# A change to a kernel

A Trainium2 kernel in Tile. Each change is traced through the code before it is run; then its result is given, and at the end why.

## The kernel

This version passes the check below.

~~~python
from contextlib import ExitStack
import concourse.bass as bass
import concourse.tile as tile
from concourse import mybir
from concourse.bass import ds, ts
from concourse.masks import make_causal_mask, make_identity
from concourse._compat import with_exitstack
F32 = mybir.dt.float32
BF16 = mybir.dt.bfloat16
I32 = mybir.dt.int32
AF = mybir.ActivationFunctionType
ALU = mybir.AluOpType
AX = mybir.AxisListType
ET = mybir.EngineType
PSUM = bass.MemoryType.PSUM
DRAM = bass.MemoryType.DRAM
P = 128
NEG = -1.0e30
BIG = 3.4e38
EPS = 1e-05
HD = 16
TOP_K = 6
NOWHERE = 1 << 20
GROUPS = (2, 4, 2)
SWAP = [(i + HD) % 32 for i in range(32)]
@with_exitstack
def attn_moe_postln_kernel(
    ctx: ExitStack,
    tc: tile.TileContext,
    x: bass.AP,
    w_qkv: bass.AP,
    w_out: bass.AP,
    gate_w: bass.AP,
    gate_b: bass.AP,
    w1: bass.AP,
    w3: bass.AP,
    w2: bass.AP,
    b1: bass.AP,
    b3: bass.AP,
    b2: bass.AP,
    out: bass.AP,
):
    nc = tc.nc
    B, S, D = x.shape
    NT = S // P
    ND = D // P
    E = gate_w.shape[1]
    EH = w1.shape[1] // (E + 2)
    HC = EH // 2
    HR = E * EH
    HS = 2 * EH
    WE = 2 * 2 * EH + 2 * D
    NH = (HR + HS + P - 1) // P
    NHS = NH - HR // P
    assert D == 2 * P and S == 512 and HR % P == 0 and sum(GROUPS) == B
    def rows(j):
        return min(P, HS - j * P)
    const = ctx.enter_context(tc.tile_pool(name="const", bufs=1))
    one = ctx.enter_context(tc.tile_pool(name="one", bufs=1))
    two = ctx.enter_context(tc.tile_pool(name="two", bufs=2))
    three = ctx.enter_context(tc.tile_pool(name="three", bufs=3))
    four = ctx.enter_context(tc.tile_pool(name="four", bufs=4))
    eight = ctx.enter_context(tc.tile_pool(name="eight", bufs=8))
    ten = ctx.enter_context(tc.tile_pool(name="ten", bufs=8))
    dram = ctx.enter_context(tc.tile_pool(name="dram", bufs=1, space=DRAM))
    ps_s = ctx.enter_context(tc.tile_pool(name="ps_s", bufs=4, space=PSUM))
    ps_o = ctx.enter_context(tc.tile_pool(name="ps_o", bufs=1, space=PSUM))
    ps = ctx.enter_context(tc.tile_pool(name="ps", bufs=3, space=PSUM))
    xts = {}
    def load_x(b):
        t = two.tile([P, NT, E + D], F32, tag="x", name=f"x_{b}")
        nc.sync.dma_start(out=t[:, :, E:], in_=x[b].rearrange("(t p) d -> p t d", p=P))
        xts[b] = t
    load_x(0)
    wqkv_sb = const.tile([P, ND, 3 * D], F32, name="wqkv_sb")
    nc.scalar.dma_start(out=wqkv_sb, in_=w_qkv.rearrange("(c p) n -> p c n", p=P))
    wout_sb = const.tile([P, ND, D], F32, name="wout_sb")
    nc.sync.dma_start(out=wout_sb, in_=w_out.rearrange("(c p) n -> p c n", p=P))
    gw_sb = const.tile([P, ND, E], F32, name="gw_sb")
    nc.sync.dma_start(out=gw_sb, in_=gate_w.rearrange("(c p) n -> p c n", p=P))
    gb_sb = const.tile([P, E], F32, name="gb_sb")
    nc.sync.dma_start(out=gb_sb, in_=gate_b.partition_broadcast(P))
    b1_sb = const.tile([P, NH], F32, name="b1_sb")
    nc.sync.dma_start(out=b1_sb, in_=b1)
    b3_sb = const.tile([P, NH], F32, name="b3_sb")
    nc.sync.dma_start(out=b3_sb, in_=b3)
    b2_sb = const.tile([P, D], F32, name="b2_sb")
    nc.gpsimd.memset(b2_sb, 0.0)
    nc.sync.dma_start(out=b2_sb[: E + 1, :], in_=b2)
    ws13_sb = const.tile([P, ND, 2 * HS], F32, name="ws13_sb")
    for i, w in enumerate((w1, w3)):
        nc.sync.dma_start(
            out=ws13_sb[:, :, ts(i, HS)], in_=w[:, HR:].rearrange("(c p) n -> p c n", p=P)
        )
    ws2_sb = const.tile([P, NHS, D], F32, name="ws2_sb")
    for j in range(NHS):
        r0 = HR + j * P
        nc.sync.dma_start(out=ws2_sb[: rows(j), j, :], in_=w2[r0 : r0 + rows(j), :])
    load_x(1)
    we_sb = const.tile([P, E * WE], F32, name="we_sb")
    wev = we_sb.rearrange("p (e n) -> p e n", e=E)
    for c in range(ND):
        for i, w in enumerate((w1, w3)):
            nc.sync.dma_start(
                out=wev[:, :, (2 * c + i) * EH : (2 * c + i + 1) * EH],
                in_=w[ts(c, P), :HR].rearrange("p (e n) -> p e n", e=E),
            )
    for c in range(2):
        nc.sync.dma_start(
            out=wev[:HC, :, 4 * EH + c * D : 4 * EH + (c + 1) * D],
            in_=w2[:HR, :].rearrange("(e c p) d -> c p e d", c=2, p=HC)[c],
        )
    ident = const.tile([P, P], F32, name="ident")
    make_identity(nc, ident)
    none = const.tile([P, E + S], F32, name="none")
    mask = none[:, E:]
    nc.gpsimd.memset(mask[:, : S - P], 0.0)
    nc.vector.memset(none[:, :E].bitcast(I32), NOWHERE)
    make_causal_mask(nc, mask[:, S - P :], NEG)
    par = const.tile([P, 2], F32, name="par")
    nc.vector.tensor_reduce(
        par, ident.rearrange("p (g s i) -> p s g i", s=2, i=HD), AX.XY, ALU.add
    )
    lower = const.tile([P, E, E], F32, name="lower")
    nc.gpsimd.memset(lower, 1.0)
    nc.gpsimd.affine_select(
        out=lower,
        in_=lower,
        pattern=[[1, E], [-1, E]],
        compare_op=ALU.is_gt,
        fill=0.0,
        base=0,
        channel_multiplier=0,
    )
    ones = const.tile([P, P], F32, name="ones")
    nc.gpsimd.memset(ones, 1.0)
    before = const.tile([P, P], F32, name="before")
    nc.gpsimd.affine_select(
        out=before,
        in_=ones,
        pattern=[[1, P]],
        compare_op=ALU.is_gt,
        fill=0.0,
        base=0,
        channel_multiplier=-1,
    )
    kio = const.tile([P, TOP_K], F32, name="kio")
    nc.gpsimd.iota(
        kio, [[1, TOP_K]], base=0, channel_multiplier=0, allow_small_or_imprecise_dtypes=True
    )
    eio = const.tile([P, E], F32, name="eio")
    nc.gpsimd.iota(
        eio, [[1, E]], base=0, channel_multiplier=0, allow_small_or_imprecise_dtypes=True
    )
    pio = const.tile([P, 1], F32, name="pio")
    nc.gpsimd.iota(
        pio, [[0, 1]], base=0, channel_multiplier=1, allow_small_or_imprecise_dtypes=True
    )
    pio6 = const.tile([P, 1], F32, name="pio6")
    nc.gpsimd.iota(
        pio6, [[0, 1]], base=0, channel_multiplier=TOP_K, allow_small_or_imprecise_dtypes=True
    )
    tio = const.tile([P, NT * max(GROUPS)], F32, name="tio")
    nc.gpsimd.iota(
        tio,
        [[P, NT * max(GROUPS)]],
        base=0,
        channel_multiplier=0,
        allow_small_or_imprecise_dtypes=True,
    )
    nhalf = const.tile([P, 1], F32, name="nhalf")
    nc.gpsimd.memset(nhalf, -0.5)
    hbs1 = const.tile([P, NHS], F32, name="hbs1")
    nc.vector.tensor_scalar_mul(hbs1, b1_sb[:, HR // P :], 0.5)
    bs3_sb = b3_sb[:, HR // P :]
    v2 = const.tile([P, NT, 8, 3, HD], F32, name="v2")
    nc.gpsimd.memset(v2, 1.0)
    cT = const.tile([P, S], F32, name="cT")
    bparts = const.tile([P, 2 * EH], BF16, name="bparts")
    nc.gpsimd.memset(bparts, 0.0)
    flats = dram.tile([2, HR], F32, tag="flats", name="flats")
    def split_biases():
        for i, b_sb in enumerate((b1_sb, b3_sb)):
            pt = ps.tile([HR // P, P], F32, tag="ps", name=f"bt_{i}")
            nc.tensor.transpose(pt, b_sb[:, : HR // P], ident)
            bt = two.tile([HR // P, P], F32, tag="xgT", name=f"bts_{i}")
            nc.vector.tensor_copy(bt, pt)
            nc.sync.dma_start(out=flats[i].rearrange("(j p) -> j p", p=P), in_=bt)
        rest = ten.tile([E, 2, EH], F32, tag="eT", name="rest")
        nc.sync.dma_start(out=rest, in_=flats.rearrange("i (e n) -> e i n", e=E))
        for k in range(3):
            part = three.tile([E, 2, EH], BF16, tag="h", name=f"part_{k}")
            nc.vector.tensor_copy(part, rest)
            if k < 2:
                nc.vector.tensor_sub(rest, rest, part)
            nc.sync.dma_start(
                out=bparts[k * E : (k + 1) * E, :], in_=part.rearrange("e i n -> e (i n)")
            )
    ep = const.tile([P, 1], F32, name="ep")
    ge = const.tile([P, 1], F32, name="ge")
    nc.vector.tensor_copy(ep, pio)
    for k in (1, 2):
        nc.vector.tensor_scalar(ge, pio, k * E - 0.5, -float(E), ALU.is_gt, ALU.mult)
        nc.vector.tensor_add(ep, ep, ge)
    def layernorm(xt, nm):
        st = four.tile([P, nc.vector.BN_STATS_DIM], F32, tag="st", name=f"st_{nm}")
        nc.vector.bn_stats(st, xt)
        mv = four.tile([P, nc.vector.BN_AGGR_DIM], F32, tag="mv", name=f"mv_{nm}")
        nc.vector.bn_aggr(mv, st)
        rstd = four.tile([P, 1], F32, tag="rstd", name=f"rstd_{nm}")
        nc.vector.tensor_scalar_add(mv[:, 1:2], mv[:, 1:2], EPS)
        nc.gpsimd.tensor_tensor(rstd, mv[:, 1:2], nhalf, ALU.pow)
        nc.vector.tensor_scalar(xt, xt, mv[:, 0:1], rstd, ALU.subtract, ALU.mult)
    class Group:
        pass
    groups, group_of = [], {}
    for g, n in enumerate(GROUPS):
        o = Group()
        o.g = g
        o.batches = list(range(sum(GROUPS[:g]), sum(GROUPS[: g + 1])))
        o.cap = n * S + P
        o.tiles = n * S * TOP_K // P + E
        assert o.tiles <= P
        o.xs = dram.tile([(E * o.cap) + E * P, E + D], F32, tag=f"xs{g}", name=f"xs_{g}")
        o.ys = dram.tile([n * S * TOP_K, D], F32, tag=f"ys{g}", name=f"ys_{g}")
        o.acc = dram.tile([n * S, D], F32, tag=f"acc{g}", name=f"acc_{g}")
        o.count = None
        o.scatters = []
        groups.append(o)
        for b in o.batches:
            group_of[b] = o
    x1Ts, kept = {}, {}
    clock = {"now": 0}
    due = {}
    def later(n, fn):
        due.setdefault(clock["now"] + n, []).append(fn)
    vals = []
    for i in range(2):
        t = const.tile([P, 3, E], F32, tag=f"vals{i}", name=f"vals{i}")
        nc.gpsimd.tensor_copy(t[:, 1, :], eio)
        vals.append(t)
    cw = const.tile([P, P], F32, name="cw")
    nc.gpsimd.memset(cw, 0.0)
    nc.gpsimd.memset(cw[:, E : E + 1], 1.0)
    def attention(b):
        grp = group_of[b]
        st = {}
        def transpose_x():
            xT = st["xT"] = one.tile([P, ND, S], F32, tag="xT", name=f"xT_{b}")
            for c in range(ND):
                tp = ps.tile([P, S], F32, tag="ps", name=f"xp_{b}_{c}")
                for t in range(NT):
                    nc.tensor.transpose(tp[:, ts(t, P)], xts[b][:, t, E + c * P : E + (c + 1) * P], ident)
                nc.scalar.copy(xT[:, c, :], tp)
        def project_qk(m):
            xT = st["xT"]
            if m == 0:
                st["qT"] = one.tile([P, ND, 2, S], F32, tag="qT", name=f"qT_{b}")
                st["kT"] = one.tile([P, ND, S], F32, tag="kT", name=f"kT_{b}")
            qT, kT = st["qT"], st["kT"]
            for w in range(2):
                pr = ps.tile([P, S], F32, tag="ps", name=f"qk_{b}_{m}_{w}")
                for c in range(ND):
                    nc.tensor.matmul(
                        pr,
                        lhsT=wqkv_sb[:, c, w * D + m * P : w * D + (m + 1) * P],
                        rhs=xT[:, c, :],
                        start=(c == 0),
                        stop=(c == ND - 1),
                    )
                if w == 0:
                    nc.scalar.mul(qT[:, m, 0, :], pr, par[:, 0:1])
                    nc.vector.tensor_scalar_mul(qT[:, m, 1, :], pr, par[:, 1:2])
                else:
                    nc.scalar.copy(kT[:, m, :], pr)
        def project_v():
            xT = st["xT"]
            for t in range(NT):
                pv = ps.tile([P, D], F32, tag="ps", name=f"v_{b}_{t}")
                for c in range(ND):
                    nc.tensor.matmul(
                        pv,
                        lhsT=xT[:, c, ts(t, P)],
                        rhs=wqkv_sb[:, c, 2 * D : 3 * D],
                        start=(c == 0),
                        stop=(c == ND - 1),
                    )
                (nc.scalar.copy if t % 2 else nc.vector.tensor_copy)(
                    v2[:, t, :, ::2, :], pv.rearrange("p (g s i) -> p g s i", s=2, i=HD)
                )
        def scores(q, m, s):
            n = (q + 1) * P
            qT, kT = st["qT"], st["kT"]
            es = []
            nb = four.tile([P, 4], F32, tag="nb", name=f"nb_{b}_{q}_{m}_{s}")
            scs = []
            for r in range(4):
                sc = ps_s.tile([P, S], F32, tag="sc", name=f"sc_{b}_{q}_{m}_{s}_{r}")
                nc.tensor.matmul(
                    sc[:, :n],
                    lhsT=qT[ts(r, 32), m, s, ts(q, P)],
                    rhs=kT[ts(r, 32), m, :n],
                    start=True,
                    stop=True,
                )
                scs.append(sc)
            for r in range(4):
                e = eight.tile([P, S], F32, tag="e", name=f"e_{b}_{q}_{m}_{s}_{r}")
                nc.vector.tensor_tensor_reduce(
                    out=e[:, :n],
                    in0=scs[r][:, :n],
                    in1=mask[:, S - n :],
                    scale=-0.25,
                    scalar=BIG,
                    op0=ALU.add,
                    op1=ALU.min,
                    accum_out=nb[:, r : r + 1],
                )
                nc.gpsimd.tensor_scalar(
                    e[:, :n], e[:, :n], -1.0, nb[:, r : r + 1], ALU.mult, ALU.add
                )
                es.append(e)
            return es
        def turn_weights(q, m, s, es):
            eTs = []
            for k in range(q + 1):
                tp = ps.tile([P, S], F32, tag="ps", name=f"tp_{b}_{q}_{m}_{s}_{k}")
                for r in range(4):
                    nc.tensor.transpose(tp[:, ts(r, P)], es[r][:, ts(k, P)], ident)
                eT = ten.tile([P, S], F32, tag="eT", name=f"eT_{b}_{q}_{m}_{s}_{k}")
                nc.scalar.activation(eT, tp, AF.Exp)
                eTs.append(eT)
            return eTs
        def weighted_v(q, m, s, eTs, po):
            for k in range(q + 1):
                for r in range(4):
                    nc.tensor.matmul(
                        po[ts(r, 32), m, s, :],
                        lhsT=v2[:, k, 4 * m + r, s : s + 2, :].rearrange("p h i -> p (h i)"),
                        rhs=eTs[k][:, ts(r, P)],
                        start=(k == 0),
                        stop=(k == q),
                    )
        def normalize(q, m, po, aT):
            nm = f"{b}_{q}_{m}"
            po = po[:, m]
            t = []
            for i in range(2):
                a = two.tile([P, P], F32, tag=f"t{i}", name=f"t{i}_{nm}")
                nc.scalar.mul(a, po[:, i, :], par[:, 1:2])
                t.append(a)
            den = two.tile([P, P], F32, tag="den", name=f"den_{nm}")
            nc.vector.scalar_tensor_tensor(
                t[0], po[:, 1, :], par[:, 0:1], t[0], ALU.mult, ALU.add
            )
            nc.vector.stream_shuffle(den, t[0], SWAP)
            nc.vector.reciprocal(den, den)
            nc.vector.scalar_tensor_tensor(
                t[1], po[:, 0, :], par[:, 0:1], t[1], ALU.mult, ALU.add
            )
            nc.vector.tensor_mul(aT[:, m, :], t[1], den)
        def finish_tokens(t, aT):
            pr = ps.tile([P, D], F32, tag="ps", name=f"pr_{b}_{t}")
            for c in range(ND):
                nc.tensor.matmul(
                    pr,
                    lhsT=aT[:, c, :],
                    rhs=wout_sb[:, c, :],
                    start=(c == 0),
                    stop=(c == ND - 1),
                )
            xt = xts[b]
            nc.vector.tensor_add(xt[:, t, E:], pr, xt[:, t, E:])
            layernorm(xt[:, t, E:], f"a_{b}_{t}")
        def transpose_tokens(t):
            tp = ps.tile([P, ND, P], F32, tag="ps", name=f"x1p_{b}_{t}")
            for c in range(ND):
                nc.tensor.transpose(tp[:, c, :], xts[b][:, t, E + c * P : E + (c + 1) * P], ident)
            if t == 0:
                x1Ts[b] = one.tile([P, ND, S], F32, tag="x1T", name=f"x1T_{b}")
            nc.scalar.copy(x1Ts[b][:, :, ts(t, P)], tp)
        def gate(t):
            pl = ps.tile([P, E], F32, tag="ps", name=f"pl_{b}_{t}")
            for c in range(ND):
                nc.tensor.matmul(
                    pl,
                    lhsT=x1Ts[b][:, c, ts(t, P)],
                    rhs=gw_sb[:, c, :],
                    start=(c == 0),
                    stop=(c == ND - 1),
                )
            nm = f"{b}_{t}"
            shp = [P, E]
            nmx = two.tile([P, 1], F32, tag="nmx", name=f"nmx_{nm}")
            nc.vector.tensor_reduce(nmx, pl, AX.X, ALU.max, negate=True)
            ex = two.tile(shp, F32, tag="ex", name=f"ex_{nm}")
            sm = two.tile([P, 1], F32, tag="sm", name=f"sm_{nm}")
            nc.scalar.activation(ex, pl, AF.Exp, bias=nmx[:, 0:1], accum_out=sm[:, 0:1])
            nc.vector.reciprocal(sm, sm)
            v = vals[t % 2]
            pb = v[:, 2, :]
            nc.vector.tensor_scalar_mul(pb, ex, sm[:, 0:1])
            bi = two.tile(shp, F32, tag="bi", name=f"bi_{nm}")
            nc.vector.tensor_add(bi, pb, gb_sb)
            shp2 = [P, E, E]
            bj = bi.unsqueeze(1).to_broadcast(shp2)
            bii = bi.unsqueeze(2).to_broadcast(shp2)
            gt = one.tile(shp2, F32, tag="ohc", name=f"gt_{nm}")
            eq = one.tile(shp2, F32, tag="all3", name=f"eq_{nm}")
            nc.vector.tensor_tensor(gt, bj, bii, ALU.is_gt)
            nc.vector.tensor_tensor(eq, bj, bii, ALU.is_equal)
            nc.gpsimd.tensor_mul(eq, eq, lower)
            nc.gpsimd.tensor_add(gt, gt, eq)
            rank = two.tile(shp, F32, tag="rank", name=f"rank_{nm}")
            nc.vector.tensor_reduce(rank, gt, AX.X, ALU.add)
            sel = two.tile(shp, F32, tag="sel", name=f"sel_{nm}")
            nc.vector.tensor_scalar(sel, rank, TOP_K - 0.5, None, ALU.is_lt)
            nc.vector.tensor_mul(cw[:, :E], sel, pb)
            st["gate", t] = rank, sel
        def place(t):
            nm = f"{b}_{t}"
            rank, sel = st.pop(("gate", t))
            v = vals[t % 2]
            cnt = ps.tile([P, 2, E], F32, tag="ps", name=f"cnt_{nm}")
            for i, w in enumerate((before, ones)):
                nc.tensor.matmul(cnt[:, i, :], lhsT=w, rhs=sel, start=True, stop=True)
            pc = ps.tile([P, P], F32, tag="ps", name=f"pc_{nm}")
            nc.tensor.transpose(pc, cw, ident)
            nc.scalar.copy(cT[:, ts(t, P)], pc)
            run = four.tile([P, E], F32, tag="run", name=f"run_{nm}")
            if grp.count is None:
                nc.vector.tensor_copy(v[:, 0, :], cnt[:, 0, :])
                nc.vector.tensor_copy(run, cnt[:, 1, :])
            else:
                nc.vector.tensor_add(v[:, 0, :], cnt[:, 0, :], grp.count)
                nc.vector.tensor_add(run, cnt[:, 1, :], grp.count)
            grp.count = run
            first = ((b - grp.batches[0]) * S + t * P) * TOP_K
            nc.vector.tensor_scalar(
                xts[b][:, t, :E].bitcast(I32), rank, pio6[:, 0:1], float(first), ALU.add, ALU.add
            )
            oh = two.tile([P, TOP_K, E], F32, tag="oh", name=f"oh_{nm}")
            nc.vector.tensor_tensor(
                oh,
                rank.unsqueeze(1).to_broadcast([P, TOP_K, E]),
                kio.unsqueeze(2).to_broadcast([P, TOP_K, E]),
                ALU.is_equal,
            )
            shp3 = [P, TOP_K, 3, E]
            all3 = one.tile(shp3, F32, tag="all3", name=f"all3_{nm}")
            nc.gpsimd.tensor_mul(
                all3, oh.unsqueeze(2).to_broadcast(shp3), v.unsqueeze(1).to_broadcast(shp3)
            )
            kp = two.tile([P, 3, TOP_K], F32, tag="kp", name=f"kp_{nm}")
            nc.vector.tensor_reduce(kp.rearrange("p i k -> p k i"), all3, AX.X, ALU.add)
            if t == 0:
                kept[b] = eight.tile([P, NT, TOP_K], F32, tag="kept", name=f"kept_{b}")
            nc.vector.tensor_copy(kept[b][:, t], kp[:, 2])
            idi = two.tile([P, TOP_K], I32, tag="idi", name=f"idi_{nm}")
            nc.vector.scalar_tensor_tensor(
                idi, kp[:, 1], float(grp.cap), kp[:, 0], ALU.mult, ALU.add
            )
            st["idi", t] = idi
        def send(t, k0):
            idi = st["idi", t]
            for k in (k0, k0 + 1):
                d = nc.gpsimd.indirect_dma_start(
                    out=grp.xs,
                    out_offset=bass.IndirectOffsetOnAxis(ap=idi[:, k : k + 1], axis=0),
                    in_=xts[b][:, t, :],
                    in_offset=None,
                )
                key = f"scatter_{grp.g}"
                tc.declare_no_dep(
                    d.ins, group=key, reason="scatters of a group write disjoint slots"
                )
                tc.add_to_no_dep_group(key, d.ins)
        steps = [(q, m, s) for q in range(NT) for m in range(ND) for s in range(2)]
        done = {}
        def front(i):
            if i < len(steps):
                done[i] = scores(*steps[i])
            if 1 <= i <= len(steps):
                done[i - 1] = turn_weights(*steps[i - 1], done[i - 1])
        def back(i):
            if not 0 <= i - 2 < len(steps):
                return
            q, m, s = steps[i - 2]
            if (m, s) == (0, 0):
                done["po"] = ps_o.tile([P, ND, 2, P], F32, tag="po", name=f"po_{b}_{q}")
                done["aT"] = one.tile([P, ND, P], F32, tag="aT", name=f"aT_{b}_{q}")
            weighted_v(q, m, s, done.pop(i - 2), done["po"])
            if s == 1:
                normalize(q, m, done["po"], done["aT"])
            if (m, s) == (ND - 1, 1):
                aT = done["aT"]
                later(2, lambda: finish_tokens(q, aT))
                later(4, lambda: transpose_tokens(q))
                later(5, lambda: gate(q))
                later(7, lambda: place(q))
                for i in range(3):
                    later(8 + i, lambda i=i: send(q, 2 * i))
        first = [transpose_x, lambda: project_qk(0), lambda: project_qk(1), project_v]
        units = [
            (lambda i=i: front(i), lambda i=i: back(i)) for i in range(len(steps) + 2)
        ]
        return first, units
    def shared_units(b):
        grp = group_of[b]
        hs = {}
        def hidden(j):
            n, x1T = rows(j), x1Ts[b]
            pa = ps.tile([P, S], F32, tag="ps", name=f"pa_{b}_{j}")
            pb = ps.tile([P, S], F32, tag="ps", name=f"pb_{b}_{j}")
            for i, acc in enumerate((pa, pb)):
                for c in range(ND):
                    nc.tensor.matmul(
                        acc[:n, :],
                        lhsT=ws13_sb[:, c, i * HS + j * P : i * HS + j * P + n],
                        rhs=x1T[:, c, :],
                        start=(c == 0),
                        stop=(c == ND - 1),
                    )
            ha = ten.tile([P, S], F32, tag="eT", name=f"sha_{b}_{j}")
            nc.scalar.activation(
                ha[:n, :], pa[:n, :], AF.Identity, bias=hbs1[:n, j : j + 1], scale=0.5
            )
            h = three.tile([P, S], F32, tag="sh", name=f"sh_{b}_{j}")
            nc.scalar.activation(h[:n, :], ha[:n, :], AF.Tanh)
            nc.vector.scalar_tensor_tensor(
                h[:n, :], h[:n, :], 1.0, ha[:n, :], ALU.add, ALU.mult
            )
            nc.vector.scalar_tensor_tensor(
                h[:n, :], pb[:n, :], bs3_sb[:n, j : j + 1], h[:n, :], ALU.add, ALU.mult
            )
            hs[j] = h
        def collect(t):
            py = ps.tile([P, D], F32, tag="ps", name=f"spy_{b}_{t}")
            for j in range(NHS):
                n = rows(j)
                nc.tensor.matmul(
                    py,
                    lhsT=hs[j][:n, ts(t, P)],
                    rhs=ws2_sb[:n, j, :],
                    start=(j == 0),
                    stop=False,
                )
            nc.tensor.matmul(
                py, lhsT=cT[:, ts(t, P)], rhs=b2_sb, start=False, stop=True
            )
            z = xts[b][:, t, E:]
            nc.vector.tensor_add(z, py, z)
            at = (b - grp.batches[0]) * S + t * P
            nc.sync.dma_start(out=grp.acc[at : at + P, :], in_=z)
        units = [lambda j=j: hidden(j) for j in range(NHS)]
        units += [lambda t=t: collect(t) for t in range(NT)]
        return units
    why = "clamped on the chip, and a count of what it counts"
    def table(grp):
        g = grp.g
        nx = NT * len(grp.batches)
        shp = [P, E, nx]
        cmp = one.tile(shp, F32, tag="ohc", name=f"cmp_{g}")
        nc.vector.tensor_tensor(
            cmp,
            grp.count.unsqueeze(2).to_broadcast(shp),
            tio[:, :nx].unsqueeze(1).to_broadcast(shp),
            ALU.is_gt,
        )
        n = two.tile([P, E], F32, tag="ntile", name=f"ntile_{g}")
        nc.vector.tensor_reduce(n, cmp, AX.X, ALU.add)
        lo = one.tile([P, E, E], F32, tag="all3", name=f"lo_{g}")
        nc.vector.tensor_mul(lo, lower, n.unsqueeze(1).to_broadcast([P, E, E]))
        first = four.tile([P, E], F32, tag="first", name=f"first_{g}")
        grp.first = first
        nc.vector.tensor_reduce(first, lo, AX.X, ALU.add)
        past = two.tile([P, E], F32, tag="past", name=f"past_{g}")
        nc.vector.tensor_add(past, first, n)
        nc.vector.tensor_scalar(past, past, pio[:, 0:1], None, ALU.is_le)
        er = two.tile([P, 2], F32, tag="er", name=f"er_{g}")
        nc.vector.tensor_reduce(er[:, 0:1], past, AX.X, ALU.add)
        nc.vector.tensor_mul(past, past, n)
        i0 = two.tile([P, 1], F32, tag="i0", name=f"i0_{g}")
        nc.vector.tensor_reduce(i0, past, AX.X, ALU.add)
        nc.vector.tensor_sub(i0, pio, i0)
        nc.vector.tensor_scalar(i0, i0, float(P), None, ALU.mult)
        nc.vector.scalar_tensor_tensor(
            er[:, 1:2], er[:, 0:1], float(grp.cap), i0, ALU.mult, ALU.add
        )
        nc.vector.tensor_scalar(
            er[:, 1:2], er[:, 1:2], float(E * grp.cap + (E - 1) * P), None, ALU.min
        )
        nc.vector.tensor_scalar(er[:, 0:1], er[:, 0:1], float(E - 1), None, ALU.min)
        grp.er = er
        ends = two.tile([1, E], I32, tag="ends", name=f"ends_{g}")
        nc.vector.scalar_tensor_tensor(
            ends, eio[0:1, :], float(grp.cap), grp.count[0:1, :], ALU.mult, ALU.add
        )
        key = f"scatter_{g}"
        fills = []
        for i in range(0, E, 4):
            _, at = nc.values_load_multi_w_load_instructions(
                ends[0:1, i : i + 4],
                engines=[ET.SP],
                min_val=0,
                max_val=E * grp.cap,
                skip_runtime_bounds_check_because=why,
            )
            for r in at:
                fills.append(nc.sync.dma_start(out=grp.xs[ds(r, P), :], in_=none[:, : E + D]))
        fills.append(
            nc.sync.dma_start(
                out=grp.xs[E * grp.cap :, :].rearrange("(p n) d -> p n d", n=E),
                in_=none[:, : E + D].unsqueeze(1).to_broadcast([P, E, E + D]),
            )
        )
        for d in fills:
            tc.declare_no_dep(d.ins, group=key, reason="these slots are no token's")
            tc.add_to_no_dep_group(key, d.ins)
    def spread(grp):
        g = grp.g
        rows_ps = []
        for i in range(2):
            pt = ps.tile([1, P], F32, tag="ps", name=f"pt_{g}_{i}")
            nc.tensor.transpose(pt, grp.er[:, i : i + 1], ident)
            ti = two.tile([1, P], I32, tag=f"ti{i}", name=f"ti_{g}_{i}")
            nc.vector.tensor_copy(ti, pt)
            rows_ps.append(ti)
        grp.te, grp.tr = rows_ps
        many = two.tile([P, P], F32, tag="hT", name=f"many_{g}")
        nc.vector.tensor_scalar_mul(many, ones, grp.er[:, 0:1])
        pt = ps.tile([P, P], F32, tag="ps", name=f"pm_{g}")
        nc.tensor.transpose(pt, many, ident)
        grp.pick = two.tile([P, P], BF16, tag="pick", name=f"pick_{g}")
        nc.vector.tensor_scalar(grp.pick, pt, ep[:, 0:1], None, ALU.is_equal)
    def expert_units(grp):
        g = grp.g
        st = {"bank": 0}
        def bank(name, shape):
            st["bank"] += 1
            if g == len(groups) - 1 and st["bank"] % 2:
                return ps_s.tile(shape, F32, tag="sc", name=name)
            return ps.tile(shape, F32, tag="ps", name=name)
        def fetch(j):
            if j >= grp.tiles:
                return
            if j % 4 == 0:
                n = min(4, grp.tiles - j)
                _, st["e"] = nc.values_load_multi_w_load_instructions(
                    grp.te[0:1, j : j + n],
                    engines=[ET.PE, ET.SP],
                    min_val=0,
                    max_val=E - 1,
                    skip_runtime_bounds_check_because=why,
                )
                _, st["r"] = nc.values_load_multi_w_load_instructions(
                    grp.tr[0:1, j : j + n],
                    engines=[ET.SP],
                    min_val=0,
                    max_val=E * grp.cap + (E - 1) * P,
                    skip_runtime_bounds_check_because=why,
                )
            e, r = st["e"][j % 4], st["r"][j % 4]
            xg = three.tile([P, D], F32, tag="xg", name=f"xg_{g}_{j}")
            nc.sync.dma_start(out=xg, in_=grp.xs[ds(r, P), E:])
            at = eight.tile([P, 1], F32, tag="yat", name=f"yat_{g}_{j}")
            nc.sync.dma_start(out=at, in_=grp.xs[ds(r, P), ds(e, 1)])
            st["xg", j] = xg, e
            st["at", j] = at
        def turn(j):
            tp = bank(f"tb_{g}_{j}", [P, 4, P])
            if j + 1 < grp.tiles:
                xg = st["xg", j + 1][0]
                for c in range(ND):
                    nc.tensor.transpose(tp[:, c, :], xg[:, ts(c, P)], ident)
            if 0 <= j - 2:
                h, e = st["h", j - 2]
                for c in range(2):
                    nc.tensor.transpose(tp[:HC, 2 + c, :], h[:, ts(c, HC)], ident)
            if j + 1 < grp.tiles:
                xgT = two.tile([P, ND, P], F32, tag="xgT", name=f"xgT_{g}_{j}")
                nc.scalar.copy(xgT, tp[:, :ND, :])
                st["xgT", j + 1] = xgT
            if 0 <= j - 2:
                hT = two.tile([HC, 2, P], F32, tag="hT", name=f"hT_{g}_{j}")
                nc.scalar.copy(hT, tp[:HC, 2:, :])
                st["hT", j - 2] = hT
        def up(j):
            e = st["xg", j][1]
            xgT = st["xgT", j]
            pab = bank(f"pab_{g}_{j}", [P, 2 * EH])
            for c in range(ND):
                nc.tensor.matmul(
                    pab,
                    lhsT=xgT[:, c, :],
                    rhs=we_sb[:, ds(e * WE + c * 2 * EH, 2 * EH)],
                    start=(c == 0),
                    stop=False,
                )
            nc.tensor.matmul(
                pab,
                lhsT=grp.pick[:, j : j + 1].to_broadcast([P, P]),
                rhs=bparts,
                start=False,
                stop=True,
            )
            h = three.tile([P, EH], F32, tag="h", name=f"h_{g}_{j}")
            nc.scalar.activation(h, pab[:, :EH], AF.Tanh, scale=0.5)
            nc.vector.scalar_tensor_tensor(h, h, 1.0, pab[:, :EH], ALU.add, ALU.mult)
            nc.vector.scalar_tensor_tensor(h, h, 0.5, pab[:, EH:], ALU.mult, ALU.mult)
            st["h", j] = h, e
        def down(j):
            if j < 0:
                return
            hT, e = st["hT", j], st["h", j][1]
            py = bank(f"py_{g}_{j}", [P, D])
            for c in range(2):
                nc.tensor.matmul(
                    py,
                    lhsT=hT[:, c, :],
                    rhs=we_sb[:HC, ds(e * WE + 4 * EH + c * D, D)],
                    start=(c == 0),
                    stop=(c == 1),
                )
            y = three.tile([P, D], F32, tag="y", name=f"y_{g}_{j}")
            nc.scalar.copy(y, py)
            d = nc.gpsimd.indirect_dma_start(
                out=grp.ys,
                out_offset=bass.IndirectOffsetOnAxis(ap=st["at", j].bitcast(I32), axis=0),
                in_=y,
                in_offset=None,
                bounds_check=len(grp.batches) * S * TOP_K - 1,
                oob_is_err=False,
            )
            key = f"rows_{g}"
            tc.declare_no_dep(d.ins, group=key, reason="a token's six rows are different rows")
            tc.add_to_no_dep_group(key, d.ins)
        def start():
            for j in range(3):
                fetch(j)
            turn(-1)
        units = [start]
        for j in range(grp.tiles + 2):
            def unit(j=j):
                fetch(j + 3)
                turn(j)
                if j < grp.tiles:
                    up(j)
                down(j - 2)
            units.append(unit)
        return units
    def combine_units(grp):
        tiles = [(b, t) for b in grp.batches for t in range(NT)]
        st = {}
        def load(i):
            if i >= len(tiles):
                return
            b, t = tiles[i]
            at = (b - grp.batches[0]) * S + t * P
            o = two.tile([P, D], F32, tag="o", name=f"o_{b}_{t}")
            nc.sync.dma_start(out=o, in_=grp.acc[at : at + P, :])
            yk = []
            for k in range(0, TOP_K, 2):
                y2 = three.tile([P, 2, D], F32, tag="yg", name=f"yg_{b}_{t}_{k}")
                nc.sync.dma_start(
                    out=y2,
                    in_=grp.ys[at * TOP_K : (at + P) * TOP_K, :].rearrange(
                        "(p k) d -> p k d", k=TOP_K
                    )[:, k : k + 2, :],
                )
                yk += [y2[:, 0, :], y2[:, 1, :]]
            st[i] = o, yk
        def total(i):
            b, t = tiles[i]
            o, yk = st.pop(i)
            for k, y in enumerate(yk):
                nc.vector.scalar_tensor_tensor(
                    o, y, kept[b][:, t, k : k + 1], o, ALU.mult, ALU.add
                )
            layernorm(o, f"f_{b}_{t}")
            nc.sync.dma_start(out=out[b, ts(t, P), :], in_=o)
        units = [lambda: load(0)]
        for i in range(len(tiles)):
            units.append(lambda i=i: (load(i + 1), total(i)))
        return units
    parts = [attention(b) for b in range(B)]
    line, sent = [], {}
    def nothing():
        pass
    def add(fn, behind=nothing):
        line.append((fn, behind))
    for fn in parts[0][0]:
        add(fn)
    rest = []
    for b in range(B):
        own = parts[b][1]
        for i, (fn, behind) in enumerate(own[:-2]):
            if i >= 5 and rest:
                add(lambda fn=fn, also=rest.pop(0): (fn(), also()), behind)
            else:
                add(fn, behind)
        nxt = parts[b + 1][0] if b + 1 < B else [nothing] * 4
        add(lambda a=own[-2][0], c=nxt[0]: (a(), c()), own[-2][1])
        add(lambda a=own[-1][0], c=nxt[1]: (a(), c()), own[-1][1])
        sent[b] = len(line) - 1 + 10
        add(nxt[2])
        add(nxt[3])
        rest = shared_units(b)
        if b + 2 < B:
            rest.append(lambda b=b: load_x(b + 2))
    for _ in range(9):
        add(nothing)
    for fn in rest:
        add(fn)
    LEAD = 7
    starts = [sent[g.batches[-1]] for g in groups]
    beside = {}
    def put(at, fn):
        beside.setdefault(min(at, len(line)), []).append(fn)
    put(10, split_biases)
    for g, grp in enumerate(groups):
        put(starts[g], lambda grp=grp: table(grp))
        put(starts[g] + 2, lambda grp=grp: spread(grp))
        units = expert_units(grp)
        put(starts[g] + 4, units[0])
        units = units[1:]
        if g >= 1:
            c = combine_units(groups[g - 1])
            k = max(1, len(units) // len(c))
            for i, u in enumerate(c):
                units.insert(min(len(units), 8 + i * (k + 1)), u)
        lo = starts[g] + LEAD
        hi = starts[g + 1] + LEAD if g + 1 < len(groups) else lo
        for i, u in enumerate(units):
            put(lo + (hi - lo) * i // len(units), u)
    with tc.manual_schedule(engines={ET.PE}):
        for i, (fn, behind) in enumerate(line):
            clock["now"] = i
            fn()
            for f in due.pop(i, []):
                f()
            for f in beside.pop(i, []):
                f()
            behind()
        for i in sorted(beside):
            for f in beside[i]:
                f()
        for fn in combine_units(groups[-1]):
            fn()
_INS = ["x", "w_qkv", "w_out", "gate_w", "gate_b", "w1", "w3", "w2", "b1", "b3", "b2"]
def kernel(**inputs):
    import numpy as np
    import concourse.bacc as bacc
    from concourse.bass_utils import run_bass_kernel_spmd
    f = {k[3:]: np.asarray(v) for k, v in inputs.items()}
    d = f["attn_x"].shape[-1]
    def units(routed, shared):
        return np.concatenate([routed.reshape(-1, d), shared]).T
    def columns(routed, shared):
        a = np.concatenate([routed.reshape(-1), shared])
        return np.pad(a, (0, -a.size % P)).reshape(-1, P).T
    given = {
        "x": f["attn_x"],
        "w_qkv": f["attn_w_qkv"],
        "w_out": f["attn_w_out"],
        "gate_w": f["ffn_gate_w"].T,
        "gate_b": f["ffn_gate_b"],
        "w1": units(f["ffn_w1"], f["ffn_ws1"]),
        "w3": units(f["ffn_w3"], f["ffn_ws3"]),
        "w2": np.concatenate(
            [f["ffn_w2"].transpose(0, 2, 1).reshape(-1, d), f["ffn_ws2"].T]
        ),
        "b1": columns(f["ffn_b1"], f["ffn_bs1"]),
        "b3": columns(f["ffn_b3"], f["ffn_bs3"]),
        "b2": np.concatenate([f["ffn_b2"], f["ffn_bs2"][None]]),
    }
    nc = bacc.Bacc("TRN2", target_bir_lowering=False, num_devices=1)
    arrays, args = {}, []
    for name in _INS:
        a = np.ascontiguousarray(given[name])
        arrays[f"in_{name}"] = a
        args.append(
            nc.dram_tensor(
                f"in_{name}", a.shape, mybir.dt.from_np(a.dtype), kind="ExternalInput"
            ).ap()
        )
    o = nc.dram_tensor("out_0", f["attn_x"].shape, F32, kind="ExternalOutput").ap()
    with tile.TileContext(nc) as tc:
        attn_moe_postln_kernel(tc, *args, o)
    r = run_bass_kernel_spmd(nc, [arrays], core_ids=[0])
    return r.results[0]["out_0"]
~~~

## The check

Each version is built for the chip and then run in the instruction-level simulator with its race detector on. The run must end, and the outputs must be finite and agree with the reference within bounds. A version can fail by a data race, a semaphore race, a deadlock, NaN or inf, wrong values, a read of memory that it has not written, or a refusal by the build. The simulator fills memory that was never written with NaN and refuses most reads of bytes that still belong to an earlier tile. Tile gives a tile its slot at its first write; tiles of one tag take their slots in the order in which the code first writes them, while other ready work may be reordered; a deadlock over slots is found when the kernel is built.

## Change 1, to the kernel above

~~~diff
--- before.py
+++ after.py
@@ -46,10 +46,10 @@
     ND = D // P
     E = gate_w.shape[1]
     EH = w1.shape[1] // (E + 2)
-    HC = EH // 2
+    HB = P // 2
+    HA = EH - HB
     HR = E * EH
     HS = 2 * EH
-    WE = 2 * 2 * EH + 2 * D
     NH = (HR + HS + P - 1) // P
     NHS = NH - HR // P
     assert D == 2 * P and S == 512 and HR % P == 0 and sum(GROUPS) == B
@@ -97,19 +97,19 @@
         r0 = HR + j * P
         nc.sync.dma_start(out=ws2_sb[: rows(j), j, :], in_=w2[r0 : r0 + rows(j), :])
     load_x(1)
-    we_sb = const.tile([P, E * WE], F32, name="we_sb")
-    wev = we_sb.rearrange("p (e n) -> p e n", e=E)
+    w13 = dram.tile([E, P, ND, 2 * EH], F32, tag="w13", name="w13")
     for c in range(ND):
-        for i, w in enumerate((w1, w3)):
+        for w, lo, hi, at in ((w1, 0, EH, 0), (w3, HA, EH, EH), (w3, 0, HA, EH + HB)):
             nc.sync.dma_start(
-                out=wev[:, :, (2 * c + i) * EH : (2 * c + i + 1) * EH],
-                in_=w[ts(c, P), :HR].rearrange("p (e n) -> p e n", e=E),
-            )
-    for c in range(2):
-        nc.sync.dma_start(
-            out=wev[:HC, :, 4 * EH + c * D : 4 * EH + (c + 1) * D],
-            in_=w2[:HR, :].rearrange("(e c p) d -> c p e d", c=2, p=HC)[c],
-        )
+                out=w13[:, :, c, at : at + hi - lo],
+                in_=w[ts(c, P), :HR].rearrange("p (e n) -> e p n", e=E)[:, :, lo:hi],
+            )
+    w2_sb = const.tile([P, E * 2 * D], F32, name="w2_sb")
+    w2e = w2_sb.rearrange("p (e n) -> p e n", e=E)
+    nc.gpsimd.memset(w2e[HB:, :, D:], 0.0)
+    w2v = w2[:HR, :].rearrange("(e n) d -> n e d", n=EH)
+    nc.sync.dma_start(out=w2e[:HA, :, :D], in_=w2v[:HA])
+    nc.sync.dma_start(out=w2e[:HB, :, D:], in_=w2v[HA:])
     ident = const.tile([P, P], F32, name="ident")
     make_identity(nc, ident)
     none = const.tile([P, E + S], F32, name="none")
@@ -176,32 +176,14 @@
     v2 = const.tile([P, NT, 8, 3, HD], F32, name="v2")
     nc.gpsimd.memset(v2, 1.0)
     cT = const.tile([P, S], F32, name="cT")
-    bparts = const.tile([P, 2 * EH], BF16, name="bparts")
-    nc.gpsimd.memset(bparts, 0.0)
     flats = dram.tile([2, HR], F32, tag="flats", name="flats")
-    def split_biases():
+    def lay_out_biases():
         for i, b_sb in enumerate((b1_sb, b3_sb)):
             pt = ps.tile([HR // P, P], F32, tag="ps", name=f"bt_{i}")
             nc.tensor.transpose(pt, b_sb[:, : HR // P], ident)
             bt = two.tile([HR // P, P], F32, tag="xgT", name=f"bts_{i}")
             nc.vector.tensor_copy(bt, pt)
             nc.sync.dma_start(out=flats[i].rearrange("(j p) -> j p", p=P), in_=bt)
-        rest = ten.tile([E, 2, EH], F32, tag="eT", name="rest")
-        nc.sync.dma_start(out=rest, in_=flats.rearrange("i (e n) -> e i n", e=E))
-        for k in range(3):
-            part = three.tile([E, 2, EH], BF16, tag="h", name=f"part_{k}")
-            nc.vector.tensor_copy(part, rest)
-            if k < 2:
-                nc.vector.tensor_sub(rest, rest, part)
-            nc.sync.dma_start(
-                out=bparts[k * E : (k + 1) * E, :], in_=part.rearrange("e i n -> e (i n)")
-            )
-    ep = const.tile([P, 1], F32, name="ep")
-    ge = const.tile([P, 1], F32, name="ge")
-    nc.vector.tensor_copy(ep, pio)
-    for k in (1, 2):
-        nc.vector.tensor_scalar(ge, pio, k * E - 0.5, -float(E), ALU.is_gt, ALU.mult)
-        nc.vector.tensor_add(ep, ep, ge)
     def layernorm(xt, nm):
         st = four.tile([P, nc.vector.BN_STATS_DIM], F32, tag="st", name=f"st_{nm}")
         nc.vector.bn_stats(st, xt)
@@ -627,12 +609,26 @@
             nc.vector.tensor_copy(ti, pt)
             rows_ps.append(ti)
         grp.te, grp.tr = rows_ps
-        many = two.tile([P, P], F32, tag="hT", name=f"many_{g}")
-        nc.vector.tensor_scalar_mul(many, ones, grp.er[:, 0:1])
-        pt = ps.tile([P, P], F32, tag="ps", name=f"pm_{g}")
+        br = ten.tile([E, S], F32, tag="eT", name=f"br_{g}")
+        f1, f3 = (flats[i].rearrange("(e n) -> e n", e=E) for i in range(2))
+        nc.sync.dma_start(out=br[:, :EH], in_=f1)
+        nc.sync.dma_start(out=br[:, EH : EH + HB], in_=f3[:, HA:])
+        nc.sync.dma_start(out=br[:, EH + HB : 2 * EH], in_=f3[:, :HA])
+        nc.sync.dma_start(out=br[:, 2 * EH : 2 * EH + P - HA], in_=f3[:, : P - HA])
+        many = two.tile([P, E], F32, tag="many", name=f"many_{g}")
+        nc.vector.tensor_scalar_mul(many, ones[:, :E], grp.er[:, 0:1])
+        pt = ps.tile([E, P], F32, tag="ps", name=f"pm_{g}")
         nc.tensor.transpose(pt, many, ident)
-        grp.pick = two.tile([P, P], BF16, tag="pick", name=f"pick_{g}")
-        nc.vector.tensor_scalar(grp.pick, pt, ep[:, 0:1], None, ALU.is_equal)
+        pick = ten.tile([E, P], F32, tag="eT", name=f"pick_{g}")
+        nc.vector.tensor_scalar(pick, pt, pio[:E, 0:1], None, ALU.is_equal)
+        grp.bias = two.tile([P, 4, P], F32, tag="bias", name=f"bias_{g}")
+        pc = ps.tile([P, 4, P], F32, tag="ps", name=f"pbias_{g}")
+        for i, at in enumerate((0, HA, EH + HB, EH)):
+            nc.tensor.matmul(
+                pc[:, i, :], lhsT=br[:, at : at + P], rhs=pick, start=True, stop=True
+            )
+        nc.scalar.mul(grp.bias[:, :2, :], pc[:, :2, :], 0.5)
+        nc.scalar.copy(grp.bias[:, 2:, :], pc[:, 2:, :])
     def expert_units(grp):
         g = grp.g
         st = {"bank": 0}
@@ -661,6 +657,12 @@
                     skip_runtime_bounds_check_because=why,
                 )
             e, r = st["e"][j % 4], st["r"][j % 4]
+            wt = four.tile([P, ND * 2 * EH], F32, tag="wt", name=f"wt_{g}_{j}")
+            nc.sync.dma_start(
+                out=wt,
+                in_=w13[ds(e, 1)].rearrange("o p c n -> p (o c n)"),
+            )
+            st["wt", j] = wt
             xg = three.tile([P, D], F32, tag="xg", name=f"xg_{g}_{j}")
             nc.sync.dma_start(out=xg, in_=grp.xs[ds(r, P), E:])
             at = eight.tile([P, 1], F32, tag="yat", name=f"yat_{g}_{j}")
@@ -668,57 +670,53 @@
             st["xg", j] = xg, e
             st["at", j] = at
         def turn(j):
-            tp = bank(f"tb_{g}_{j}", [P, 4, P])
-            if j + 1 < grp.tiles:
-                xg = st["xg", j + 1][0]
-                for c in range(ND):
-                    nc.tensor.transpose(tp[:, c, :], xg[:, ts(c, P)], ident)
-            if 0 <= j - 2:
-                h, e = st["h", j - 2]
-                for c in range(2):
-                    nc.tensor.transpose(tp[:HC, 2 + c, :], h[:, ts(c, HC)], ident)
-            if j + 1 < grp.tiles:
-                xgT = two.tile([P, ND, P], F32, tag="xgT", name=f"xgT_{g}_{j}")
-                nc.scalar.copy(xgT, tp[:, :ND, :])
-                st["xgT", j + 1] = xgT
-            if 0 <= j - 2:
-                hT = two.tile([HC, 2, P], F32, tag="hT", name=f"hT_{g}_{j}")
-                nc.scalar.copy(hT, tp[:HC, 2:, :])
-                st["hT", j - 2] = hT
+            if j >= grp.tiles:
+                return
+            xg = st["xg", j][0]
+            tp = bank(f"xgp_{g}_{j}", [P, ND, P])
+            for c in range(ND):
+                nc.tensor.transpose(tp[:, c, :], xg[:, ts(c, P)], ident)
+            xgT = two.tile([P, ND, P], F32, tag="xgT", name=f"xgT_{g}_{j}")
+            nc.scalar.copy(xgT, tp)
+            st["xgT", j] = xgT
         def up(j):
             e = st["xg", j][1]
-            xgT = st["xgT", j]
-            pab = bank(f"pab_{g}_{j}", [P, 2 * EH])
-            for c in range(ND):
-                nc.tensor.matmul(
-                    pab,
-                    lhsT=xgT[:, c, :],
-                    rhs=we_sb[:, ds(e * WE + c * 2 * EH, 2 * EH)],
-                    start=(c == 0),
-                    stop=False,
-                )
-            nc.tensor.matmul(
-                pab,
-                lhsT=grp.pick[:, j : j + 1].to_broadcast([P, P]),
-                rhs=bparts,
-                start=False,
-                stop=True,
-            )
-            h = three.tile([P, EH], F32, tag="h", name=f"h_{g}_{j}")
-            nc.scalar.activation(h, pab[:, :EH], AF.Tanh, scale=0.5)
-            nc.vector.scalar_tensor_tensor(h, h, 1.0, pab[:, :EH], ALU.add, ALU.mult)
-            nc.vector.scalar_tensor_tensor(h, h, 0.5, pab[:, EH:], ALU.mult, ALU.mult)
+            xgT, wt = st["xgT", j], st["wt", j]
+            pab = bank(f"pab_{g}_{j}", [P, 3, P])
+            for i, (at, n) in enumerate(((0, P), (HA, P), (EH + HB, HA))):
+                for c in range(ND):
+                    nc.tensor.matmul(
+                        pab[:n, i, :],
+                        lhsT=wt[:, c * 2 * EH + at : c * 2 * EH + at + n],
+                        rhs=xgT[:, c, :],
+                        start=(c == 0),
+                        stop=(c == ND - 1),
+                    )
+            bias = grp.bias[:, :, j : j + 1]
+            u = two.tile([P, 2, P], F32, tag="u", name=f"u_{g}_{j}")
+            nc.vector.scalar_tensor_tensor(
+                u, pab[:, :2, :], 0.5, bias[:, :2].to_broadcast([P, 2, P]), ALU.mult, ALU.add
+            )
+            h = three.tile([P, 2, P], F32, tag="h", name=f"h_{g}_{j}")
+            nc.scalar.activation(h, u, AF.Tanh)
+            nc.vector.scalar_tensor_tensor(h, h, 1.0, u, ALU.add, ALU.mult)
+            nc.vector.scalar_tensor_tensor(
+                h[:HA, 0, :], pab[:HA, 2, :], bias[:HA, 2, :], h[:HA, 0, :], ALU.add, ALU.mult
+            )
+            nc.vector.scalar_tensor_tensor(
+                h[:HB, 1, :], pab[HB:, 1, :], bias[:HB, 3, :], h[:HB, 1, :], ALU.add, ALU.mult
+            )
             st["h", j] = h, e
         def down(j):
             if j < 0:
                 return
-            hT, e = st["hT", j], st["h", j][1]
+            h, e = st["h", j]
             py = bank(f"py_{g}_{j}", [P, D])
-            for c in range(2):
+            for c, n in enumerate((HA, P)):
                 nc.tensor.matmul(
                     py,
-                    lhsT=hT[:, c, :],
-                    rhs=we_sb[:HC, ds(e * WE + 4 * EH + c * D, D)],
+                    lhsT=h[:n, c, :],
+                    rhs=w2_sb[:n, ds(e * 2 * D + c * D, D)],
                     start=(c == 0),
                     stop=(c == 1),
                 )
@@ -738,12 +736,11 @@
         def start():
             for j in range(3):
                 fetch(j)
-            turn(-1)
-        units = [start]
+        units = [start, lambda: turn(0)]
         for j in range(grp.tiles + 2):
             def unit(j=j):
                 fetch(j + 3)
-                turn(j)
+                turn(j + 1)
                 if j < grp.tiles:
                     up(j)
                 down(j - 2)
@@ -812,25 +809,26 @@
         add(nothing)
     for fn in rest:
         add(fn)
-    LEAD = 7
+    LEAD = 6
     starts = [sent[g.batches[-1]] for g in groups]
     beside = {}
     def put(at, fn):
         beside.setdefault(min(at, len(line)), []).append(fn)
-    put(10, split_biases)
+    put(10, lay_out_biases)
     for g, grp in enumerate(groups):
         put(starts[g], lambda grp=grp: table(grp))
         put(starts[g] + 2, lambda grp=grp: spread(grp))
         units = expert_units(grp)
         put(starts[g] + 4, units[0])
-        units = units[1:]
+        put(starts[g] + 5, units[1])
+        units = units[2:]
         if g >= 1:
             c = combine_units(groups[g - 1])
             k = max(1, len(units) // len(c))
             for i, u in enumerate(c):
                 units.insert(min(len(units), 8 + i * (k + 1)), u)
         lo = starts[g] + LEAD
-        hi = starts[g + 1] + LEAD if g + 1 < len(groups) else lo
+        hi = starts[g + 1] + 4 if g + 1 < len(groups) else lo
         for i, u in enumerate(units):
             put(lo + (hi - lo) * i // len(units), u)
     with tc.manual_schedule(engines={ET.PE}):
~~~

### Trace

1. The hunks in diff order.
   - Constants: HB=64, HA=EH-64; HC and WE go.
   - Weights: `we_sb` goes. DRAM tile `w13` [E,P,ND,2EH] and SBUF `w2_sb` [P,E*2*D] arrive, with a GpSimd memset and two loads.
   - Biases: `bparts`, the bf16 split, `ep` and `ge` go; `flats` stays.
   - `spread`: `br` and `pick` in tag eT, `many` [P,E], `bias` [P,4,P], PSUM `pm` and `pbias` in tag ps.
   - `fetch`: `wt` in pool four. `turn`: only the x transpose.
   - `up`: hidden-major `pab` [P,3,P], `u`, `h` [P,2,P]. `down` reads `h` directly.
   - `start` loses turn(-1); a `turn(0)` unit is added; LEAD is 6 and `hi` is starts[g+1]+4.

2. Columns of `w13` per c: w1[0:EH] at 0, w3[HA:EH] (64 wide) at EH, w3[0:HA] at EH+64, ending at EH+64+HA = 2EH. There is no gap. The reading slices are (0,128), (HA,128), (EH+64,HA). Slice 1 runs from HA to HA+128 = EH+64, so rows 0..63 are w1 units HA..EH-1 and rows 64..127 are w3 units HA..EH-1. Slice 2 is w3 units 0..HA-1. Slice 0 is w1 units 0..127, of which HA are used. The pairs match.

3. Biases. `br` is b1 at 0..EH, b3[HA:] at EH, b3[:HA] at EH+64, and b3[:128-HA] from 2EH to 2EH+128-HA = EH+192. The furthest read is EH+64+128 = EH+192, so every column read is written. Slots: 0 is b1[0:128]; 1 is b1[HA:], then b3[HA:]; 2 starts with b3[0:HA]; 3 starts with b3[HA:]. Uses are `bias[:HA, 2, :]` and `bias[:HB, 3, :]`, both correct. `pt` [E,P] holds er[tile] in each row; compared with `pio[:E]` it is one-hot over experts, so out[unit,tile] is that expert's bias.

4. Arithmetic. u = 0.5*pab + 0.5*b1, because `nc.scalar.mul(grp.bias[:, :2, :], pc[:, :2, :], 0.5)` halves slots 0 and 1. Then (tanh(u)+1)*u equals a*sigmoid(a). The old form used the final 0.5 instead, so no factor is lost. h[:HA,0] and h[:64,1] are then multiplied by w3 plus b3.

5. Does stale or unwritten data enter `down`? Chunk 0 uses n=HA rows of both operands; `w2e[:HA, :, :D]` is loaded. Chunk 1 uses 128 rows: h[64:,1] is finite, since u covers pab[:, :2] in full, and the weights there come from `memset(w2e[HB:, :, D:], 0.0)`. Rows 0..63 are loaded from `w2v[HA:]`, which has 64 rows. Finite times zero is zero; nothing unwritten is read.

6. Operand legality. The last product reads pab[64:128,1] in PSUM with a [64,1] SBUF scalar and h[:64,1] in SBUF at partition 0. The Trainium skill's hang condition needs two SBUF tensor inputs starting in different quadrants; here only one tensor is in SBUF, and the scalar shares its quadrant. There is one PSUM tensor input, within the limit. `pab` takes 1536 bytes and `pbias` 2048, each one bank. The groups in a bank run one after another, so a later start clears only bits, as the PSUM page states, and finished sums keep their data.

7. Ring counts. `wt` has four slots: start takes tiles 0,1,2; unit 0 takes tile 3; unit 1's fetch(4) needs tile 0's slot, last read by up(0) in unit 0. In the middle, unit 20's fetch(23) needs tile 19, read in unit 19. At the end fetch returns for j >= tiles. `xg` has three: fetch(3) in unit 0 needs tile 0, read by turn(0), a unit earlier. `h` has three: up(3) needs h 0, read by down(0) in unit 2. `yat` holds about six of eight. Units tiles and tiles+1 skip `up` and run the last two `down` calls.

8. Could `br` and `pick` deadlock on tag eT? The pool called ten has bufs=8, and TensorE is held in written order. sent is the last unit's line plus 10; two projection lines follow that unit, so starts is i=7 of the next batch and spread is at i=9. There front(9) has just written eT for step 8 (q=2, three tiles), and step 7 (q=1) still holds two until `behind`. That is 5 live, 7 with the new pair. The rest unit there is a later one; with NHS=3 it is a collect, and a hidden would give its `ha` back without TensorE. It fits. At q=3 two steps would hold all 8, but spread never falls there. For the last group attention is finished.

9. Order across groups. The last unit of g lands at most at starts[g+1]+3, and start of g+1 at +4, so `wt` slots are taken in the order of use. spread(g+1) at +2 uses the second `bias` slot while g's is read; g+2 takes the first after g is finished. Combine units of g sit in g+1's list from +6 on, after every row scatter of g.

10. Who writes before the first read? `flats` is written at line 10 and read in spread far later; `w13` is written at setup. Both are Tile tiles, so their waits are generated, dynamic index included. `e` is loaded for PE and SP, covering `w13[ds(e, 1)]` and `w2_sb`. The grouping `p (o c n)` has o of size 1 and c, n contiguous, so it is one run per partition.

11. Space: `we_sb` cost E*(4EH+512)*4 bytes. `w2_sb` costs E*2048, four `wt` 64EH, `bias` 4096, `u` 2048. With E at least 8 the removed E*16*EH exceeds the additions at ordinary EH. EH is not printed; the slices need EH <= 192 and at least 96.

12. Forecast: no fault was followed to a failure. The riskiest new access is the eT pair in spread, closed by its position at i=9 with 7 of 8 slots held; next is the PSUM read at partition 64. What remains is the unprinted EH and the size-1 regrouping. A pass is expected.

Verdict before the run: it passes the check (chance of passing: 80 in 100).

### Result

The version passed the check. It also gave the right result on a Trainium2 chip.

## Why change 1 passed

A near version deadlocked:

~~~text
DeadlockException: Deadlock detected!
Tile o_2_2_18192 (needed by I-18193, InstDMACopy from kernel.py::759) is waiting for a slot of tag 'o' of pool 'two' (bufs=2); all of that tag's slots are held by o_2_0_17925, o_2_1_18051.
Tile wt_1_111_17500 (needed by I-17501, InstDMACopy from kernel.py::661) is waiting for a slot of tag 'wt' of pool 'four' (bufs=4); all of that tag's slots are held by wt_1_110_17418, wt_2_0_17470, wt_2_1_17476, wt_2_2_17482.
If the tiles on a line above must be live at the same time, raise bufs= for their tag or give some of them another tag.
  line 886, in kernel: with tile.TileContext(nc) as tc:
~~~

From that version to this one:

~~~diff
--- before.py
+++ after.py
@@ -737,6 +737,5 @@
             for j in range(3):
                 fetch(j)
-            turn(0)
-        units = [start]
+        units = [start, lambda: turn(0)]
         for j in range(grp.tiles + 2):
             def unit(j=j):
@@ -811,5 +810,5 @@
     for fn in rest:
         add(fn)
-    LEAD = 7
+    LEAD = 6
     starts = [sent[g.batches[-1]] for g in groups]
     beside = {}
@@ -822,5 +821,6 @@
         units = expert_units(grp)
         put(starts[g] + 4, units[0])
-        units = units[1:]
+        put(starts[g] + 5, units[1])
+        units = units[2:]
         if g >= 1:
             c = combine_units(groups[g - 1])
@@ -829,5 +829,5 @@
                 units.insert(min(len(units), 8 + i * (k + 1)), u)
         lo = starts[g] + LEAD
-        hi = starts[g + 1] + LEAD if g + 1 < len(groups) else lo
+        hi = starts[g + 1] + 4 if g + 1 < len(groups) else lo
         for i, u in enumerate(units):
             put(lo + (hi - lo) * i // len(units), u)
~~~

The place most easily broken is the join of two groups on tag `wt`, which has four slots. `start` of the next group takes three at starts[g+1]+4. Here `hi = starts[g + 1] + 4`, so the floor division puts the old group's last unit at +3 or earlier; all its `wt` tiles are written, and all its `up` calls issued, before `wt` of the new group.

The near version had `hi = starts[g + 1] + LEAD` with LEAD 7, so units of group 1 could land as late as +6. The message shows the outcome: wt_1_111_17500 wants a slot while wt_1_110_17418, wt_2_0_17470, wt_2_1_17476 and wt_2_2_17482 hold all four. The new group's readers come later in the code, so only wt_1_110 could be freed. Its reader is `up(110)`. In that unit `turn(j + 1)`, with j = 110, is written before `up(j)`, TensorE keeps written order, and `turn(111)` needs xg_1_111, which `fetch` loads from the sync queue after wt_1_111. That last link is inferred: the message names neither the reader nor xg_1_111, and o_2_0 and o_2_1, which come later in the code and are loaded from the same queue, already hold slots, so that queue is not kept in strict written order. The `o` line is likely downstream: group 1's combine reads `ys`, which its unfinished tiles still have to write.

The rule, that tiles of one tag take slots in written order, comes from the checker's statement. The near version gave no program. This version also ran correctly on a chip.

The trace in hindsight. The forecast was right. Step 9 decided it: the last unit of g at +3 at most, the new `start` at +4, "so `wt` slots are taken in the order of use". It named the very tag that deadlocked in the near version. Step 7 gave the ring inside one group, which is where four slots suffice. The sums in step 11 and "With NHS=3" in step 8 rested on sizes that are not printed; the range of EH follows from the printed slices, but EH itself is not printed. The pass settles that the build has space and takes the size-1 regrouping, and that the PSUM read at partition 64 is accepted; the chip run gives the right result with both.

To carry over. When a change adds a pool tag that is filled ahead by a prefetch and shared by successive groups, check that the old group's last unit is written before the new group's prefetch takes slots, using the real bounds of the placement formula.
